# A change to a kernel

A Trainium2 kernel in Tile for eight cores. Each change is traced through the code before it is run; then its result is given, and at the end why.

## The inputs

From the reference program:

~~~python
kernel_name = 'mk_adj_resnorm_d4_adj_r2_aa1e63'
~~~

The reference program's inputs, by name, type and shape, before any split over the cores:

~~~text
x: bfloat16 [2048, 256]
adj: bfloat16 [2048, 2048]
L0_gnn_W: bfloat16 [8, 256, 32]
L0_gnn_b: bfloat16 [8, 32]
L1_gnn_W: bfloat16 [256, 1024]
L1_gnn_a: bfloat16 [4, 512, 1]
L2_gnn_W1: bfloat16 [512, 256]
L2_gnn_b1: bfloat16 [256]
L2_gnn_W2: bfloat16 [512, 256]
L2_gnn_b2: bfloat16 [256]
L3_gnn_W: bfloat16 [256, 256]
~~~

## The kernel

This version passes the check below.

~~~python
import concourse.bass as bass
from concourse import mybir
from concourse.masks import make_identity
BF = mybir.dt.bfloat16
F32 = mybir.dt.float32
ACTF = mybir.ActivationFunctionType
ALU = mybir.AluOpType
ENG = mybir.EngineType
XW = 262
def input_shard_spec():
    return {"adj": (("core_a", "core_b", "hbm"), None)}
def kernel(tc, ins, outs):
    nc = tc.nc
    out = outs[0]
    groups = [list(range(8))]
    x, adj = ins["x"], ins["adj"]
    W0, b0 = ins["L0_gnn_W"], ins["L0_gnn_b"]
    W1, a1 = ins["L1_gnn_W"], ins["L1_gnn_a"]
    W2a, b2a, W2b, b2b = ins["L2_gnn_W1"], ins["L2_gnn_b1"], ins["L2_gnn_W2"], ins["L2_gnn_b2"]
    W3 = ins["L3_gnn_W"]
    with tc.sbuf_pool(name="sb", bufs=1) as sb, tc.sbuf_pool(name="wk", bufs=2) as wk, \
            tc.psum_pool(name="ps", bufs=1) as ps, \
            tc.manual_schedule(engines={ENG.PE, ENG.DVE, ENG.Activation, ENG.Pool}):
        def bank_a(shape, dt=F32):
            return ps.tile(shape, dt, name="pa", tag="a", bufs=4)
        def bank_t(shape, dt=BF):
            return ps.tile(shape, dt, name="pt", tag="t", bufs=2)
        def bank_y():
            return ps.tile([128, 256], F32, name="py", tag="y", bufs=2)
        a16 = sb.tile([16, 128], BF, name="a16")
        W1_sb = [sb.tile([128, 1024], BF, name=f"W1_sb{k}") for k in range(2)]
        adj_sb = [sb.tile([128, 2, 512], BF, name=f"adj_sb{g}") for g in range(4)]
        x_all = [sb.tile([128, 2, 2, 256], BF, name=f"x_all{g}") for g in range(4)]
        x_own = sb.tile([128, 2, 256], BF, name="x_own")
        W0_sb = [sb.tile([128, 8, 32], BF, name=f"W0_sb{k}") for k in range(2)]
        bias = sb.tile([1, 3, 256], BF, name="bias")
        W2a_sb = sb.tile([128, 4, 256], BF, name="W2a_sb")
        W2b_sb = sb.tile([128, 4, 256], BF, name="W2b_sb")
        W3_sb = sb.tile([128, 2, 256], BF, name="W3_sb")
        adjv = adj[:, :].rearrange("(p b) j -> p b j", b=2)
        xv = x[:, :].rearrange("(r p f) d -> p r f d", r=8, p=128)
        nc.sync.dma_start(out=a16[:], in_=a1[:, :, :].flatten().rearrange("(q d) -> q d", d=128))
        for kc in range(2):
            nc.sync.dma_start(out=W1_sb[kc][:], in_=W1[kc * 128:(kc + 1) * 128, :])
        for g in range(4):
            nc.sync.dma_start(out=adj_sb[g][:], in_=adjv[:, :, g * 512:(g + 1) * 512])
            nc.sync.dma_start(out=x_all[g][:], in_=xv[:, 2 * g:2 * g + 2])
        for kc in range(2):
            nc.sync.dma_start(out=W0_sb[kc][:], in_=W0[:, kc * 128:(kc + 1) * 128, :].rearrange("h k e -> k h e"))
        pid = nc.sync.partition_id()
        nc.sync.dma_start(out=x_own[:], in_=x[bass.ds(pid * 256, 256), :].rearrange("(p f) d -> p f d", f=2))
        for n, bsrc in enumerate((b0[:, :].flatten(), b2a[:], b2b[:])):
            nc.sync.dma_start(out=bias[:, n], in_=bsrc.unsqueeze(0))
        nc.scalar.preload_act_table_set("natural_log_exp_and_others")
        ident = sb.tile([128, 128], BF, name="ident")
        make_identity(nc, ident[:])
        junk = sb.tile([128, 512], BF, name="junk")
        nc.vector.memset(junk[:], 0.0)
        ones = sb.tile([128, 128], BF, name="ones")
        nc.vector.memset(ones[:], 1.0)
        eps = sb.tile([128, 1], F32, name="eps")
        nc.vector.memset(eps[:], 1e-5)
        one1 = sb.tile([128, 1], F32, name="one1")
        nc.vector.memset(one1[:], 1.0)
        identp = sb.tile([128, 2, 256], BF, name="identp")
        nc.gpsimd.memset(identp[:], 0.0)
        for b in range(2):
            nc.gpsimd.tensor_copy(identp[:, b, b * 128:(b + 1) * 128], ident[:])
        X32 = [sb.tile([128, 4, XW // 2], F32, name=f"X{b}") for b in range(2)]
        X = [X32[b][:].bitcast(BF) for b in range(2)]
        for b in range(2):
            nc.gpsimd.memset(X[b][:, :, 257:258], 0.0)
        x1 = sb.tile([128, 2, 256], BF, name="x1")
        e2_own = sb.tile([128, 2, 256], BF, name="e2_own")
        e3_own = sb.tile([128, 2, 256], BF, name="e3_own")
        e4_own = sb.tile([128, 2, 256], BF, name="e4_own")
        o_own = sb.tile([128, 2, 256], BF, name="o_own")
        EH32 = [[sb.tile([128, 8, XW // 2], F32, name=f"EH{h}_{b}") for b in range(2)] for h in range(4)]
        EH = [[EH32[h][b][:].bitcast(BF) for b in range(2)] for h in range(4)]
        E2 = [sb.tile([128, 8, 256], BF, name=f"E2_{b}") for b in range(2)]
        E3 = [sb.tile([128, 8, 256], BF, name=f"E3_{b}") for b in range(2)]
        E4 = [sb.tile([128, 8, 256], BF, name=f"E4_{b}") for b in range(2)]
        EO = [sb.tile([128, 8, 256], BF, name=f"EO_{b}") for b in range(2)]
        adjT = sb.tile([128, 16, 2, 128], BF, name="adjT")
        eaT = [[sb.tile([128, 4, 256], BF, name=f"eaT{f}_{q}") for q in range(2)] for f in range(2)]
        def warm(n, width=256):
            pt = bank_t([128, 512], F32)
            for _ in range(n):
                nc.tensor.matmul(pt[:, 0:width], lhsT=junk[:, 0:128], rhs=junk[:, 0:width], start=True, stop=True)
        def exchange(pairs):
            with tc.collective(replica_groups=groups, shared_outs=[o[:] for o, _ in pairs], sems=len(pairs)) as cc:
                for sem, (o, i) in zip(cc.sems, pairs):
                    inc = cc.remote_dma_broadcast_einops(o[:], i, remote_sem=sem, repeat="R p f -> S p R f")
                    cc.wait_inc(sem, inc, acquire=[o[:]])
        def agg_mm(accs, src, n, c, extra):
            for dc in range(2):
                nc.tensor.matmul(accs[dc][:], lhsT=src[:, dc * 128:(dc + 1) * 128],
                                 rhs=adjT[:, c].rearrange("p a i -> p (a i)"),
                                 start=(n == 0 and not extra), stop=(n == 15))
        def evac_agg(accs):
            res = wk.tile([128, 2, 256], BF, name="aggT")
            nc.scalar.copy(res[:, 0], accs[0][:])
            nc.vector.tensor_copy(res[:, 1], accs[1][:])
            return res
        def ln_stats(src):
            st = wk.tile([128, 6], F32, name="st", bufs=4)
            mv = wk.tile([128, 2], F32, name="mv", bufs=4)
            lv = wk.tile([128, 1], F32, name="lv", bufs=4)
            rs = wk.tile([128, 1], F32, name="rs", bufs=4)
            nc.vector.bn_stats(st[:], src)
            nc.vector.bn_aggr(mv[:], st[:])
            nc.scalar.activation(lv[:], mv[:, 1:2], ACTF.Ln, bias=eps[:])
            nc.scalar.activation(rs[:], lv[:], ACTF.Exp, scale=-0.5)
            return mv, rs
        def ln_apply(dst, src, mv, rs):
            nc.vector.tensor_scalar(dst, src, mv[:, 0:1], rs[:], ALU.subtract, ALU.mult)
        def transpose_own(dst, src, b):
            pt = bank_t([128, 2, 128])
            for dc in range(2):
                nc.tensor.transpose(pt[:, dc], src[:, b, dc * 128:(dc + 1) * 128], ident[:])
            nc.vector.tensor_copy(dst[:, :, b * 128:(b + 1) * 128], pt[:])
        warm(12)
        pt = bank_t([128, 16])
        nc.tensor.transpose(pt[:], a16[:], ident[0:16, 0:16])
        aT = sb.tile([128, 16], BF, name="aT")
        nc.vector.tensor_copy(aT[:], pt[:])
        W1T = sb.tile([128, 2, 8, 128], BF, name="W1T")
        for kc in range(2):
            pt = bank_t([128, 8, 128])
            for q in range(8):
                nc.tensor.transpose(pt[:, q], W1_sb[kc][:, q * 128:(q + 1) * 128], ident[:])
            nc.vector.tensor_copy(W1T[:, kc], pt[:])
        pw = bank_a([128, 2, 4, 2])
        for kc in range(2):
            for h in range(4):
                for dc in range(2):
                    nc.tensor.matmul(pw[:, kc, h], lhsT=W1T[:, kc, 2 * h + dc],
                                     rhs=aT[:, 4 * h + dc:4 * h + 4:2], start=(dc == 0), stop=(dc == 1))
        Wa = sb.tile([128, 2, 2, 4], BF, name="Wa")
        nc.vector.tensor_copy(Wa[:], pw[:].rearrange("p c h s -> p c s h"))
        accs = [bank_a([128, 256]) for _ in range(2)]
        def adj_tr(g):
            pt = bank_t([128, 4, 2, 128])
            for c in range(4):
                r, f = (4 * g + c) // 2, c % 2
                for b in range(2):
                    nc.tensor.transpose(pt[:, c, b], adj_sb[g][:, b, (r % 2) * 256 + f:(r % 2) * 256 + 256:2], ident[:])
            nc.vector.tensor_copy(adjT[:, 4 * g:4 * g + 4], pt[:])
        def ea_exp(g):
            for f in range(2):
                nc.scalar.activation(eaT[f][g // 2][:, 2 * (g % 2):2 * (g % 2) + 2],
                                     adjT[:, 4 * g + f:4 * g + 4:2].rearrange("p r a i -> p r (a i)"), ACTF.Exp)
        for g in range(4):
            if g == 0:
                adj_tr(0)
            if g < 3:
                adj_tr(g + 1)
            ea_exp(g)
            for c in range(4 * g, 4 * g + 4):
                agg_mm(accs, x_all[g][:, (c // 2) % 2, c % 2], c, c, False)
        aggT = evac_agg(accs)
        x1T = sb.tile([128, 2, 256], BF, name="x1T")
        ys = []
        for b in range(2):
            y = bank_y()
            ys.append(y)
            nc.tensor.matmul(y[:], lhsT=ident[:], rhs=x_own[:, b], start=True, stop=False)
            nc.tensor.matmul(y[:], lhsT=ones[0:1, :], rhs=bias[:, 0], start=False, stop=False)
            for dc in range(2):
                nc.tensor.matmul(y[:], lhsT=aggT[:, dc, b * 128:(b + 1) * 128],
                                 rhs=W0_sb[dc][:].rearrange("p h e -> p (h e)"), start=False, stop=(dc == 1))
        st = [ln_stats(ys[b][:]) for b in range(2)]
        rb = sb.tile([128, 2, 4], BF, name="rb")
        vp = sb.tile([128, 2, 4], F32, name="vp")
        sdr = sb.tile([128, 2, 8], F32, name="sdr")
        def head_rows(h, b, psd=None):
            ph = bank_a([128, 256])
            for dc in range(2):
                nc.tensor.matmul(ph[:], lhsT=x1T[:, dc, b * 128:(b + 1) * 128],
                                 rhs=W1_sb[dc][:, h * 256:(h + 1) * 256], start=(dc == 0), stop=(dc == 1))
            return ph
        for b in range(2):
            ln_apply(x1[:, b], ys[b][:], *st[b])
            transpose_own(x1T, x1, b)
            psd = bank_t([128, 8], F32)
            for dc in range(2):
                nc.tensor.matmul(psd[:], lhsT=x1T[:, dc, b * 128:(b + 1) * 128],
                                 rhs=Wa[:, dc].rearrange("p s h -> p (s h)"), start=(dc == 0), stop=(dc == 1))
            ph = head_rows(0, b)
            nc.vector.tensor_copy(sdr[:, b], psd[:])
            nc.scalar.activation(vp[:, b], sdr[:, b, 4:8], ACTF.Exp, scale=0.01)
            if b == 0:
                nc.scalar.activation(X[b][:, 0, 0:256], ph[:], ACTF.Copy, scale=vp[:, b, 0:1])
            else:
                nc.vector.tensor_scalar(X[b][:, 0, 0:256], ph[:], vp[:, b, 0:1], None, ALU.mult)
            nc.scalar.activation(X32[b][:, :, 129:130], sdr[:, b, 4:8].unsqueeze(2), ACTF.Exp, scale=0.99)
            nc.vector.tensor_scalar(X[b][:, :, 256:257], vp[:, b].unsqueeze(2), 4.0, None, ALU.mult)
            nc.vector.tensor_copy(X32[b][:, :, 130:131], sdr[:, b, 4:8].unsqueeze(2))
            nc.scalar.activation(rb[:, b], sdr[:, b, 0:4], ACTF.Exp, scale=0.99)
        with tc.collective(replica_groups=groups, shared_outs=[EH32[h][b][:] for h in range(4) for b in range(2)],
                           sems=8) as cc:
            def send(h, b):
                sem = cc.sems[2 * h + b]
                inc = cc.remote_dma_broadcast_einops(EH32[h][b][:], X32[b][:, h], remote_sem=sem, repeat="R p f -> S p R f")
                cc.wait_inc(sem, inc, acquire=[EH32[h][b][:]])
            send(0, 0)
            send(0, 1)
            r_bc = sb.tile([128, 4, 256], BF, name="r_bc")
            for hp in range(2):
                pr = bank_a([128, 2, 256])
                for hh in range(2):
                    for b in range(2):
                        nc.tensor.matmul(pr[:, hh, b * 128:(b + 1) * 128],
                                         lhsT=rb[:, b, 2 * hp + hh:2 * hp + hh + 1].to_broadcast([128, 128]),
                                         rhs=ident[:], start=True, stop=True)
                nc.vector.tensor_copy(r_bc[:, 2 * hp:2 * hp + 2], pr[:])
            for h in range(1, 4):
                for b in range(2):
                    ph = head_rows(h, b)
                    nc.scalar.activation(X[b][:, h, 0:256], ph[:], ACTF.Copy, scale=vp[:, b, h:h + 1])
                    send(h, b)
        for wt, src in ((W2a_sb, W2a), (W2b_sb, W2b), (W3_sb, W3)):
            nc.gpsimd.memset(wt[:, 0, 0:2], 0.0)
            nc.sync.dma_start(out=wt[:], in_=src[:, :].rearrange("(c k) n -> k c n", k=128))
        dg = bank_t([128, 2], F32)
        for b in range(2):
            for c in range(16):
                nc.tensor.matmul(dg[:, b:b + 1], lhsT=adjT[:, c, b], rhs=ones[:, 0:1], start=(c == 0), stop=(c == 15))
        dinv = sb.tile([128, 2], F32, name="dinv")
        nc.scalar.activation(dinv[:], dg[:], ACTF.Ln, bias=one1[:])
        nc.scalar.activation(dinv[:], dinv[:], ACTF.Exp, scale=-0.5)
        y1 = [bank_y() for _ in range(2)]
        for b in range(2):
            nc.tensor.matmul(y1[b][:], lhsT=ident[:], rhs=x1[:, b], start=True, stop=False)
        pend = None
        def finish(pend):
            h, att = pend
            for b in range(2):
                nc.tensor.matmul(y1[b][:], lhsT=ident[:], rhs=att[:, b], start=False, stop=(h == 3))
        for h in range(4):
            po = [bank_a([128, 257]) for _ in range(2)]
            for g in range(4):
                f, r0 = g // 2, (4 * g) % 8
                P = wk.tile([128, 4, 256], BF, name="P", bufs=8)
                for k in range(4):
                    nc.vector.tensor_scalar(P[:, k], r_bc[:, h], EH32[h][f][:, r0 + k, 129:130], 1.0,
                                            ALU.mult, ALU.max)
                nc.vector.tensor_tensor(P[:, 2:4], P[:, 2:4], eaT[f][r0 // 4][:, 2:4], ALU.mult)
                nc.gpsimd.tensor_tensor(P[:, 0:2], P[:, 0:2], eaT[f][r0 // 4][:, 0:2], ALU.mult)
                for k in (2, 3, 0, 1):
                    n = 4 * g + k
                    for b in range(2):
                        nc.tensor.matmul(po[b][:], lhsT=P[:, k, b * 128:(b + 1) * 128],
                                         rhs=EH[h][f][:, r0 + k, 0:257], start=(n == 2), stop=(n == 13))
                if g == 2 and pend is not None:
                    finish(pend)
            att = wk.tile([128, 2, 256], BF, name="att")
            for b in range(2):
                rz = wk.tile([128, 1], F32, name="rz", bufs=4)
                nc.scalar.activation(rz[:], po[b][:, 256:257], ACTF.Ln)
                nc.scalar.activation(rz[:], rz[:], ACTF.Exp, scale=-1.0)
                nc.scalar.activation(att[:, b], po[b][:, 0:256], ACTF.Copy, scale=rz[:])
            pend = (h, att)
        finish(pend)
        x2f = sb.tile([128, 2, 256], F32, name="x2f")
        st = [ln_stats(y1[b][:]) for b in range(2)]
        for b in range(2):
            ln_apply(e2_own[:, b], y1[b][:], *st[b])
        exchange([(E2[0], e2_own[:, 0]), (E2[1], e2_own[:, 1])])
        for b in range(2):
            nc.vector.tensor_copy(x2f[:, b], e2_own[:, b])
        order = [(f, r) for f in range(2) for r in range(8)]
        x2T = sb.tile([128, 2, 256], BF, name="x2T")
        for b in range(2):
            transpose_own(x2T, e2_own, b)
        warm(20)
        accs = [bank_a([128, 256]) for _ in range(2)]
        ys = [bank_y() for _ in range(2)]
        for b in range(2):
            nc.tensor.matmul(ys[b][:], lhsT=ones[0:1, :], rhs=bias[:, 1], start=True, stop=False)
            for dc in range(2):
                nc.tensor.matmul(ys[b][:], lhsT=x2T[:, dc, b * 128:(b + 1) * 128], rhs=W2a_sb[:, dc], start=False, stop=False)
        for n, (f, r) in enumerate(order):
            agg_mm(accs, E2[f][:, r], n, 2 * r + f, False)
        aggT = evac_agg(accs)
        xh = sb.tile([128, 2, 256], F32, name="xh")
        for b in range(2):
            for dc in range(2):
                nc.tensor.matmul(ys[b][:], lhsT=aggT[:, dc, b * 128:(b + 1) * 128], rhs=W2a_sb[:, 2 + dc], start=False, stop=(dc == 1))
        nc.scalar.activation(e3_own[:, 0], ys[0][:], ACTF.Relu)
        nc.vector.tensor_scalar(e3_own[:, 1], ys[1][:], 0.0, None, ALU.max)
        exchange([(E3[0], e3_own[:, 0]), (E3[1], e3_own[:, 1])])
        hT = sb.tile([128, 2, 256], BF, name="hT")
        for b in range(2):
            transpose_own(hT, e3_own, b)
            nc.vector.tensor_tensor(xh[:, b], e3_own[:, b], x2f[:, b], ALU.add)
        warm(20)
        accs = [bank_a([128, 256]) for _ in range(2)]
        ys = [bank_y() for _ in range(2)]
        for b in range(2):
            nc.tensor.matmul(ys[b][:], lhsT=ones[0:1, :], rhs=bias[:, 2], start=True, stop=False)
            for dc in range(2):
                nc.tensor.matmul(ys[b][:], lhsT=hT[:, dc, b * 128:(b + 1) * 128], rhs=W2b_sb[:, dc], start=False, stop=False)
        for n, (f, r) in enumerate(order):
            agg_mm(accs, E3[f][:, r], n, 2 * r + f, False)
        aggT = evac_agg(accs)
        x3f = sb.tile([128, 2, 256], F32, name="x3f")
        y3 = [wk.tile([128, 256], F32, name="y3") for _ in range(2)]
        st = []
        for b in range(2):
            for dc in range(2):
                nc.tensor.matmul(ys[b][:], lhsT=aggT[:, dc, b * 128:(b + 1) * 128], rhs=W2b_sb[:, 2 + dc], start=False, stop=(dc == 1))
            nc.vector.scalar_tensor_tensor(y3[b][:], ys[b][:], 0.0, xh[:, b], ALU.max, ALU.add)
            st.append(ln_stats(y3[b][:]))
        for b in range(2):
            rd = wk.tile([128, 1], F32, name="rd")
            nc.vector.tensor_tensor(rd[:], st[b][1][:], dinv[:, b:b + 1], ALU.mult)
            ln_apply(e4_own[:, b], y3[b][:], st[b][0], rd)
        exchange([(E4[0], e4_own[:, 0]), (E4[1], e4_own[:, 1])])
        for b in range(2):
            ln_apply(x3f[:, b], y3[b][:], *st[b])
        accs = [bank_a([128, 256]) for _ in range(2)]
        for b in range(2):
            for dc in range(2):
                nc.tensor.matmul(accs[dc][:], lhsT=e4_own[:, b, dc * 128:(dc + 1) * 128], rhs=identp[:, b],
                                 start=(b == 0), stop=False)
        warm(20)
        for n, (f, r) in enumerate(order):
            agg_mm(accs, E4[f][:, r], n, 2 * r + f, True)
        aggT = evac_agg(accs)
        st, y4 = [], []
        for b in range(2):
            y = bank_y()
            for dc in range(2):
                nc.tensor.matmul(y[:], lhsT=aggT[:, dc, b * 128:(b + 1) * 128], rhs=W3_sb[:, dc], start=(dc == 0), stop=(dc == 1))
            z = wk.tile([128, 256], F32, name="z")
            nc.scalar.activation(z[:], y[:], ACTF.Relu, scale=dinv[:, b:b + 1])
            y4.append(wk.tile([128, 256], F32, name="y4"))
            nc.vector.tensor_tensor(y4[b][:], z[:], x3f[:, b], ALU.add)
            st.append(ln_stats(y4[b][:]))
        for b in range(2):
            ln_apply(o_own[:, b], y4[b][:], *st[b])
        exchange([(EO[0], o_own[:, 0]), (EO[1], o_own[:, 1])])
        ov = out[:, :].rearrange("(r p f) d -> p r f d", r=8, p=128)
        for b in range(2):
            nc.sync.dma_start(out=ov[:, :, b], in_=EO[b][:])
~~~

## The check

Each version is built for the chip and then run in the instruction-level simulator with its race detector on. The run must end, and the outputs must be finite and agree with the reference within bounds. A version can fail by a data race, a semaphore race, a deadlock, NaN or inf, wrong values, a read of memory that it has not written, or a refusal by the build. The simulator fills memory that was never written with NaN and refuses most reads of bytes that still belong to an earlier tile. Tile gives a tile its slot at its first write; tiles of one tag take their slots in the order in which the code first writes them, while other ready work may be reordered; a deadlock over slots is found when the kernel is built. The race detector takes semaphore waits and drains, with what follows from them, as order. Queue order serves between TensorE's matmuls and transposes, except in the row-tile case below; on another engine it does not order a compute instruction's write after an earlier compute instruction's read, whatever the distance. It also counts as data races, when nothing orders them, two engines on one PSUM bank and 32-partition quadrant, reads included; two matmuls from different row tiles of one tiling mode into one bank and quadrant; and two Pool instructions in which different Q7 cores both read or both write the same 16 partitions, the cores being counted from each operand's start partition. A wait on an engine's compute instruction covers its earlier compute instructions. Most reads of SBUF or PSUM bytes last written under another tensor's name are refused, padding included.

## Change 1, to the kernel above

~~~diff
--- before.py
+++ after.py
@@ -6,7 +6,8 @@
 ACTF = mybir.ActivationFunctionType
 ALU = mybir.AluOpType
 ENG = mybir.EngineType
-XW = 262
+XW = 264
+CL = 20.0
 def input_shard_spec():
     return {"adj": (("core_a", "core_b", "hbm"), None)}
 def kernel(tc, ins, outs):
@@ -66,17 +67,25 @@
         nc.gpsimd.memset(identp[:], 0.0)
         for b in range(2):
             nc.gpsimd.tensor_copy(identp[:, b, b * 128:(b + 1) * 128], ident[:])
-        X32 = [sb.tile([128, 4, XW // 2], F32, name=f"X{b}") for b in range(2)]
-        X = [X32[b][:].bitcast(BF) for b in range(2)]
-        for b in range(2):
-            nc.gpsimd.memset(X[b][:, :, 257:258], 0.0)
-        x1 = sb.tile([128, 2, 256], BF, name="x1")
+        X1 = sb.tile([128, 2, 258], BF, name="X1")
+        nc.gpsimd.memset(X1[:, :, 256:257], 4.0)
+        nc.gpsimd.memset(X1[:, :, 257:258], 0.0)
+        x1 = X1[:, :, 0:256]
+        D32 = [sb.tile([128, 8], F32, name=f"D{b}") for b in range(2)]
+        ED = [sb.tile([128, 8, 8], F32, name=f"ED{b}") for b in range(2)]
+        E1 = [sb.tile([128, 8, 258], BF, name=f"E1_{b}") for b in range(2)]
+        X32 = [None] + [sb.tile([128, 2, XW // 2], F32, name=f"X{h}") for h in range(1, 4)]
+        X = [None] + [X32[h][:].bitcast(BF) for h in range(1, 4)]
+        EH32 = [None] + [sb.tile([128, 8, 2, XW // 2], F32, name=f"EH{h}") for h in range(1, 4)]
+        EH = [None] + [EH32[h][:].bitcast(BF) for h in range(1, 4)]
+        for h in range(1, 4):
+            nc.gpsimd.memset(X[h][:, :, 257:258], 0.0)
+        for b in range(2):
+            nc.gpsimd.memset(D32[b][:], 0.0)
         e2_own = sb.tile([128, 2, 256], BF, name="e2_own")
         e3_own = sb.tile([128, 2, 256], BF, name="e3_own")
         e4_own = sb.tile([128, 2, 256], BF, name="e4_own")
         o_own = sb.tile([128, 2, 256], BF, name="o_own")
-        EH32 = [[sb.tile([128, 8, XW // 2], F32, name=f"EH{h}_{b}") for b in range(2)] for h in range(4)]
-        EH = [[EH32[h][b][:].bitcast(BF) for b in range(2)] for h in range(4)]
         E2 = [sb.tile([128, 8, 256], BF, name=f"E2_{b}") for b in range(2)]
         E3 = [sb.tile([128, 8, 256], BF, name=f"E3_{b}") for b in range(2)]
         E4 = [sb.tile([128, 8, 256], BF, name=f"E4_{b}") for b in range(2)]
@@ -170,55 +179,60 @@
                 nc.tensor.matmul(y[:], lhsT=aggT[:, dc, b * 128:(b + 1) * 128],
                                  rhs=W0_sb[dc][:].rearrange("p h e -> p (h e)"), start=False, stop=(dc == 1))
         st = [ln_stats(ys[b][:]) for b in range(2)]
-        rb = sb.tile([128, 2, 4], BF, name="rb")
         vp = sb.tile([128, 2, 4], F32, name="vp")
         sdr = sb.tile([128, 2, 8], F32, name="sdr")
-        def head_rows(h, b, psd=None):
-            ph = bank_a([128, 256])
-            for dc in range(2):
-                nc.tensor.matmul(ph[:], lhsT=x1T[:, dc, b * 128:(b + 1) * 128],
-                                 rhs=W1_sb[dc][:, h * 256:(h + 1) * 256], start=(dc == 0), stop=(dc == 1))
-            return ph
-        for b in range(2):
-            ln_apply(x1[:, b], ys[b][:], *st[b])
-            transpose_own(x1T, x1, b)
-            psd = bank_t([128, 8], F32)
-            for dc in range(2):
-                nc.tensor.matmul(psd[:], lhsT=x1T[:, dc, b * 128:(b + 1) * 128],
-                                 rhs=Wa[:, dc].rearrange("p s h -> p (s h)"), start=(dc == 0), stop=(dc == 1))
-            ph = head_rows(0, b)
-            nc.vector.tensor_copy(sdr[:, b], psd[:])
-            nc.scalar.activation(vp[:, b], sdr[:, b, 4:8], ACTF.Exp, scale=0.01)
-            if b == 0:
-                nc.scalar.activation(X[b][:, 0, 0:256], ph[:], ACTF.Copy, scale=vp[:, b, 0:1])
-            else:
-                nc.vector.tensor_scalar(X[b][:, 0, 0:256], ph[:], vp[:, b, 0:1], None, ALU.mult)
-            nc.scalar.activation(X32[b][:, :, 129:130], sdr[:, b, 4:8].unsqueeze(2), ACTF.Exp, scale=0.99)
-            nc.vector.tensor_scalar(X[b][:, :, 256:257], vp[:, b].unsqueeze(2), 4.0, None, ALU.mult)
-            nc.vector.tensor_copy(X32[b][:, :, 130:131], sdr[:, b, 4:8].unsqueeze(2))
-            nc.scalar.activation(rb[:, b], sdr[:, b, 0:4], ACTF.Exp, scale=0.99)
-        with tc.collective(replica_groups=groups, shared_outs=[EH32[h][b][:] for h in range(4) for b in range(2)],
-                           sems=8) as cc:
-            def send(h, b):
-                sem = cc.sems[2 * h + b]
-                inc = cc.remote_dma_broadcast_einops(EH32[h][b][:], X32[b][:, h], remote_sem=sem, repeat="R p f -> S p R f")
-                cc.wait_inc(sem, inc, acquire=[EH32[h][b][:]])
-            send(0, 0)
-            send(0, 1)
-            r_bc = sb.tile([128, 4, 256], BF, name="r_bc")
+        sdc = sb.tile([128, 2, 8], F32, name="sdc")
+        s99 = sb.tile([128, 2, 4], F32, name="s99")
+        shl = sb.tile([128, 2, 2, 4], BF, name="shl")
+        r_bc = sb.tile([128, 4, 256], BF, name="r_bc")
+        s_bc = sb.tile([128, 4, 256], F32, name="s_bc")
+        with tc.collective(replica_groups=groups, shared_outs=[t[:] for t in (*E1, *ED, *EH32[1:])], sems=7) as cc:
+            def send(k, dst, src):
+                inc = cc.remote_dma_broadcast_einops(dst, src, remote_sem=cc.sems[k], repeat="R p f -> S p R f")
+                cc.wait_inc(cc.sems[k], inc, acquire=[dst])
+            for b in range(2):
+                ln_apply(x1[:, b], ys[b][:], *st[b])
+                send(2 * b, E1[b][:], X1[:, b])
+                transpose_own(x1T, x1, b)
+                psd = bank_t([128, 8], F32)
+                for dc in range(2):
+                    nc.tensor.matmul(psd[:], lhsT=x1T[:, dc, b * 128:(b + 1) * 128],
+                                     rhs=Wa[:, dc].rearrange("p s h -> p (s h)"), start=(dc == 0), stop=(dc == 1))
+                nc.vector.tensor_scalar(sdc[:, b], psd[:], CL, -CL, ALU.min, ALU.max)
+                nc.scalar.activation(vp[:, b], sdc[:, b, 4:8], ACTF.Exp, scale=0.01)
+                nc.scalar.activation(D32[b][:, 0:1], sdc[:, b, 4:5], ACTF.Exp)
+                nc.vector.tensor_scalar(D32[b][:, 2:3], sdc[:, b, 4:5], 0.99, None, ALU.mult)
+                nc.vector.tensor_scalar(D32[b][:, 3:4], sdc[:, b, 4:5], 0.01, None, ALU.mult)
+                nc.vector.tensor_copy(sdr[:, b], psd[:])
+                nc.vector.tensor_copy(D32[b][:, 4:5], sdr[:, b, 4:5])
+                nc.vector.tensor_copy(D32[b][:, 1:2], vp[:, b, 0:1])
+                send(2 * b + 1, ED[b][:], D32[b][:])
+                nc.vector.tensor_scalar(s99[:, b], sdc[:, b, 0:4], 0.99, None, ALU.mult)
+                nc.vector.tensor_copy(shl[:, b, 0], s99[:, b])
+                nc.vector.tensor_tensor(shl[:, b, 1], s99[:, b], shl[:, b, 0], ALU.subtract)
             for hp in range(2):
                 pr = bank_a([128, 2, 256])
                 for hh in range(2):
                     for b in range(2):
-                        nc.tensor.matmul(pr[:, hh, b * 128:(b + 1) * 128],
-                                         lhsT=rb[:, b, 2 * hp + hh:2 * hp + hh + 1].to_broadcast([128, 128]),
-                                         rhs=ident[:], start=True, stop=True)
-                nc.vector.tensor_copy(r_bc[:, 2 * hp:2 * hp + 2], pr[:])
+                        for lo in range(2):
+                            nc.tensor.matmul(pr[:, hh, b * 128:(b + 1) * 128],
+                                             lhsT=shl[:, b, lo, 2 * hp + hh:2 * hp + hh + 1].to_broadcast([128, 128]),
+                                             rhs=ident[:], start=(lo == 0), stop=(lo == 1))
+                nc.scalar.activation(r_bc[:, 2 * hp:2 * hp + 2], pr[:], ACTF.Exp)
+                nc.vector.tensor_copy(s_bc[:, 2 * hp:2 * hp + 2], pr[:])
             for h in range(1, 4):
                 for b in range(2):
-                    ph = head_rows(h, b)
-                    nc.scalar.activation(X[b][:, h, 0:256], ph[:], ACTF.Copy, scale=vp[:, b, h:h + 1])
-                    send(h, b)
+                    ph = bank_a([128, 256])
+                    for dc in range(2):
+                        nc.tensor.matmul(ph[:], lhsT=x1T[:, dc, b * 128:(b + 1) * 128],
+                                         rhs=W1_sb[dc][:, h * 256:(h + 1) * 256], start=(dc == 0), stop=(dc == 1))
+                    nc.scalar.activation(X[h][:, b, 0:256], ph[:], ACTF.Copy, scale=vp[:, b, h:h + 1])
+                for b in range(2):
+                    nc.gpsimd.tensor_scalar(X[h][:, b, 256:257], vp[:, b, h:h + 1], 4.0, None, ALU.mult)
+                    nc.scalar.activation(X32[h][:, b, 129:130], sdc[:, b, 4 + h:5 + h], ACTF.Exp, scale=0.99)
+                    nc.gpsimd.tensor_copy(X32[h][:, b, 130:131], sdr[:, b, 4 + h:5 + h])
+                    nc.gpsimd.tensor_scalar(X32[h][:, b, 131:132], sdc[:, b, 4 + h:5 + h], 0.99, None, ALU.mult)
+                send(3 + h, EH32[h][:].rearrange("p r f c -> p r (f c)"), X32[h][:].rearrange("p f c -> p (f c)"))
         for wt, src in ((W2a_sb, W2a), (W2b_sb, W2b), (W3_sb, W3)):
             nc.gpsimd.memset(wt[:, 0, 0:2], 0.0)
             nc.sync.dma_start(out=wt[:], in_=src[:, :].rearrange("(c k) n -> k c n", k=128))
@@ -232,36 +246,66 @@
         y1 = [bank_y() for _ in range(2)]
         for b in range(2):
             nc.tensor.matmul(y1[b][:], lhsT=ident[:], rhs=x1[:, b], start=True, stop=False)
-        pend = None
-        def finish(pend):
-            h, att = pend
+        def att_mm(h, po, P, k, f, r, n):
             for b in range(2):
-                nc.tensor.matmul(y1[b][:], lhsT=ident[:], rhs=att[:, b], start=False, stop=(h == 3))
+                nc.tensor.matmul(po[b][:], lhsT=P[:, k, b * 128:(b + 1) * 128],
+                                 rhs=E1[f][:, r, 0:257] if h == 0 else EH[h][:, r, f, 0:257],
+                                 start=(n == 0), stop=(n == 15))
+        def tail_mm(h, att):
+            for b in range(2):
+                if h == 0:
+                    attT = wk.tile([128, 2, 128], BF, name="attT")
+                    pt = bank_t([128, 2, 128])
+                    for dc in range(2):
+                        nc.tensor.transpose(pt[:, dc], att[:, b, dc * 128:(dc + 1) * 128], ident[:])
+                    nc.scalar.copy(attT[:], pt[:])
+                    for dc in range(2):
+                        nc.tensor.matmul(y1[b][:], lhsT=attT[:, dc], rhs=W1_sb[dc][:, 0:256], start=False, stop=False)
+                else:
+                    nc.tensor.matmul(y1[b][:], lhsT=ident[:], rhs=att[:, b], start=False, stop=(h == 3))
+        pend = []
+        cnt = 0
         for h in range(4):
             po = [bank_a([128, 257]) for _ in range(2)]
+            late = None
+            n = 0
             for g in range(4):
                 f, r0 = g // 2, (4 * g) % 8
                 P = wk.tile([128, 4, 256], BF, name="P", bufs=8)
-                for k in range(4):
-                    nc.vector.tensor_scalar(P[:, k], r_bc[:, h], EH32[h][f][:, r0 + k, 129:130], 1.0,
-                                            ALU.mult, ALU.max)
-                nc.vector.tensor_tensor(P[:, 2:4], P[:, 2:4], eaT[f][r0 // 4][:, 2:4], ALU.mult)
-                nc.gpsimd.tensor_tensor(P[:, 0:2], P[:, 0:2], eaT[f][r0 // 4][:, 0:2], ALU.mult)
+                npool = 0 if (h == 0 and g < 2) else 2
                 for k in (2, 3, 0, 1):
-                    n = 4 * g + k
-                    for b in range(2):
-                        nc.tensor.matmul(po[b][:], lhsT=P[:, k, b * 128:(b + 1) * 128],
-                                         rhs=EH[h][f][:, r0 + k, 0:257], start=(n == 2), stop=(n == 13))
-                if g == 2 and pend is not None:
-                    finish(pend)
+                    r = r0 + k
+                    if k == 1 and g < 3 and h > 0:
+                        tmp = wk.tile([128, 256], F32, name="tmp", bufs=4)
+                        nc.scalar.activation(tmp[:], s_bc[:, h], ACTF.Relu, bias=EH32[h][:, r, f, 131:132])
+                        nc.scalar.activation(P[:, k], tmp[:], ACTF.Exp)
+                    elif h == 0:
+                        nc.vector.tensor_scalar(P[:, k], r_bc[:, h], ED[f][:, r, 0:1], ED[f][:, r, 1:2], ALU.mult, ALU.max)
+                    else:
+                        nc.vector.tensor_scalar(P[:, k], r_bc[:, h], EH32[h][:, r, f, 129:130], 1.0, ALU.mult, ALU.max)
+                    if k == 3:
+                        nc.vector.tensor_tensor(P[:, 2:4], P[:, 2:4], eaT[f][r0 // 4][:, 2:4], ALU.mult)
+                (nc.gpsimd if npool else nc.vector).tensor_tensor(P[:, 0:2], P[:, 0:2], eaT[f][r0 // 4][:, 0:2], ALU.mult)
+                for k in (2, 3):
+                    att_mm(h, po, P, k, f, r0 + k, n)
+                    n += 1
+                if late is not None:
+                    for k in (0, 1):
+                        att_mm(h, po, late[0], k, late[1], late[2] + k, n)
+                        n += 1
+                late = (P, f, r0)
+                if g == 2 and pend:
+                    tail_mm(*pend.pop())
+            for k in (0, 1):
+                att_mm(h, po, late[0], k, late[1], late[2] + k, n)
+                n += 1
             att = wk.tile([128, 2, 256], BF, name="att")
             for b in range(2):
                 rz = wk.tile([128, 1], F32, name="rz", bufs=4)
-                nc.scalar.activation(rz[:], po[b][:, 256:257], ACTF.Ln)
-                nc.scalar.activation(rz[:], rz[:], ACTF.Exp, scale=-1.0)
+                nc.vector.reciprocal(rz[:], po[b][:, 256:257])
                 nc.scalar.activation(att[:, b], po[b][:, 0:256], ACTF.Copy, scale=rz[:])
-            pend = (h, att)
-        finish(pend)
+            pend.append((h, att))
+        tail_mm(*pend.pop())
         x2f = sb.tile([128, 2, 256], F32, name="x2f")
         st = [ln_stats(y1[b][:]) for b in range(2)]
         for b in range(2):
~~~

### Trace

1. The hunks, in order.
 - Constants: `XW` goes from 262 to 264 and `CL = 20.0` is new.
 - Buffers: `X1` [128,2,258] with `x1` as its 0:256 view; `D32`, `ED`, `E1`; `X32`, `X`, `EH32`, `EH` re-laid per head 1 to 3, with b inside. Pool memsets are added.
 - First collective: 7 sems instead of 8. It sends x1 and a scalar tile per b, then one send per head 1..3. `rb` and `head_rows` go; `sdc`, `s99`, `shl`, `s_bc` come. `r_bc` becomes an Exp of `pr`.
 - Attention loop: head 0 uses `E1`/`ED` and is projected afterwards in `tail_mm` through `attT` and a "t" bank. Some P rows come from ScalarE through `tmp`. Matmuls of k 0,1 trail by one g. `reciprocal` replaces Ln/Exp.

2. Are all the bytes that the sends read written first? `X1[:, b]` has 258 columns: 0:256 by `ln_apply(x1[:, b], ...)`, 256 by the memset of 4.0, 257 by the memset of 0.0. `D32[b]` is memset whole, then columns 0 to 4 are rewritten. `X32[h]` has 132 words per b: words 0..127 by the `ACTF.Copy` into `X[h][:, b, 0:256]`; word 128 by bf16 columns 256 (Pool `tensor_scalar`) and 257 (memset); words 129, 130, 131 by the ScalarE Exp and two Pool instructions. 132 words, all covered, and the bitcast keeps the tensor name.

3. Do destinations and semaphores match? `send(2 * b, E1[b])` and `send(2 * b + 1, ED[b])` use indices 0,1,2,3; `send(3 + h, ...)` uses 4,5,6. Seven sems are requested and each index is used once, so no wait can be met by another send. `shared_outs` lists two E1, two ED and three EH32, each a destination once. `"p r f c -> p r (f c)"` merges contiguous dims: 2*132 = 264 words, equal to the source's `(f c)`. `acquire=[dst]` names the tensors that the loop reads. All cores run the same send order, and no send needs data received by an earlier one, so peers cannot block in a cycle.

4. Does the head algebra hold? With slope 0.01, exp(leaky(s+d)) is exp(0.01s) * exp(0.01d) * max(exp(0.99(s+d)),1), and exp(0.01s) cancels in the normalisation. Heads 1..3 carry vp = exp(0.01d) in X; P is max(r*exp(0.99d),1). The ScalarE form Relu(s_bc + word 131), with word 131 = 0.99d, then Exp, is the same number. For head 0 the rows are unscaled x1, and P = max(r * exp(d), exp(0.01d)) from ED columns 0 and 1. That is exp(0.01d) times the same maximum. Column 256 is 4.0 there and 4*vp for the others, so each head is divided by 4. Projection by `W1_sb[dc][:, 0:256]` after the weighted mean is linear and commutes with it.

5. Can the values overflow or be altered by the clamp? s and d are held to ±20, so r*exp(d) is at most about e^39.8, inside bf16 range; the adjacency factor was there before. The column 256 sum is positive since every P is positive, so the reciprocal is finite. The clamp would change values only for projections beyond 20 after a layer norm. The weights' scale is not printed, so this stays a small residual risk. The hi/lo pair in `shl` keeps s to about 16 bits, better than the former bf16 `rb`.

6. Do the `pr` accumulations destroy each other? Each 128-column region runs lo=0 with start, then lo=1, before the next region starts. A start clears bits over the whole bank and not data, as the Trainium skill's PSUM page says. A finished region keeps its sum, and region four's lo=1 still finds its own bit set. `pr` is 2*256*4 = 2048 bytes, one bank.

7. `pr` is read by two engines: `nc.scalar.activation(r_bc..., pr[:], ACTF.Exp)` and `nc.vector.tensor_copy(s_bc..., pr[:])`. Are they simultaneous readers of one bank in all four quadrants? The check counts that as a race, and the data dependencies alone give read-read no order. They are the same tile, however, and Tile's bank tracker serializes any same-bank pair from two engines within a tensor; manual scheduling fixes order but Tile still makes the semaphores. The second reader waits for the first.

8. `po[b]` is also read by VectorE (`reciprocal`) and ScalarE (`att`). Here ScalarE takes `scale=rz[:]`, so the data dependency orders them, and the other b has its own bank.

9. Matmul counts per head. g=0: n 0,1 for k 2,3. g=1: n 2,3, then g0's k 0,1 as 4,5. g=2: 6,7 and 8,9. g=3: 10,11 and 12,13. After the loop: 14,15. Start falls at n==0 and stop at 15, 16 chunks in all. `late` carries (P, f, r0) of its own g: for g=2, f=1 and r0=0; for g=3, r0=4. `E1[f][:, r, 0:257]` and `EH[h][:, r, f, 0:257]` pick the right neighbour rows.

10. Slots. "a" has four: two `pr`, six `ph`, then po pairs; each has its readers on DVE or ScalarE before the fourth successor. "t": per b one pt and one psd, two slots; psd is released by the `sdr` copy ahead of the next b's. In `tail_mm` for head 0 two pt are taken after `dg`, read by `nc.scalar.copy`. "y": ys are last read in `ln_apply` for b=1, before y1 starts. P holds at most the current, the late one and run-ahead, out of 8. `tmp` is consumed by the next ScalarE instruction.

11. Is there a cycle among in-order queues? At h=1, g=2, PE transposes att0 after matmuls that need P of g 0..2 of head 1. ScalarE's part of those P stands before its `attT` copy, and att0 stands before all of head 1 on ScalarE. VectorE's reciprocal for head 0 precedes head 1 and needs only head 0's matmuls. Every wait points to earlier text.

12. y1: identity start, two head-0 matmuls per b, then heads 1..3 with stop at 3. `pend` is popped at g==2 of heads 1..3 and once at the end, so all four are added. Each y1 has its own bank, so no other start clears its bits.

13. Operand legality. Pool touches only SBUF (among others `vp`, `sdr`, `sdc`, X tiles, P, eaT), all starting at partition 0, so each core keeps its own 16 partitions. The two pointer scalars in the head-0 `tensor_scalar` are both fp32. Row starts of 516 and 1056 bytes satisfy element alignment. Relu is filler in every table set according to the ScalarE page of the Trainium skill.

14. Space: EH shrinks by about 8 KiB, while E1, `s_bc`, `tmp` and `attT` add about 17 KiB. Growth is near 9 KiB on a total of roughly 160 KiB, far below 208 KiB.

15. Weighing: no step found a fault. The riskiest new access is the double read of `pr`, closed by the same-bank serialization within a tensor. What remains is whether the collective helper accepts the small ED rows and the four-dimensional `shared_outs`, and the clamp at 20. The forecast is that the version passes.

Verdict before the run: it passes the check (chance of passing: 81 in 100).

### Result

The version deadlocked.

~~~text
concourse.bass_interp.DeadlockException: Deadlock detected!
Tile X1_169 (needed by I-175, InstMemset from kernel.py::82) is waiting for a slot of tag 'X1' (without tag= or offset=, a tile's tag is its name) of pool 'sb' (bufs=1); all of that tag's slots are held by X1_160.
If the tiles on a line above must be live at the same time, raise bufs= for their tag or give some of them another tag.
Core 0, ins I-176, InstMemset from kernel.py::82 deadlocked waiting for instruction I-175, InstMemset from kernel.py::82 to start in instruction I-176
Core 0, ins I-177, InstMemset from kernel.py::82 deadlocked waiting for instruction I-176, InstMemset from kernel.py::82 to start in instruction I-177
Core 0, ins I-178, InstMemset from kernel.py::84 deadlocked waiting for instruction I-177, InstMemset from kernel.py::82 to start in instruction I-178
Core 0, ins I-179, InstMemset from kernel.py::84 deadlocked waiting for instruction I-178, InstMemset from kernel.py::84 to start in instruction I-179
Core 0, ins I-374, InstRemoteDMABroadcastHostgenTriggerAnt from kernel.py::189 deadlocked waiting for instruction I-179, InstMemset from kernel.py::84 to start in instruction I-374
Core 0, ins I-375, InstRegisterAlu from kernel.py::189 deadlocked waiting for instruction I-374, InstRemoteDMABroadcastHostgenTriggerAnt from kernel.py::189 to start in instruction I-375
Core 0, ins I-377, InstRemoteDMABroadcastHostgenTriggerAnt from kernel.py::191 deadlocked waiting for instruction I-374, InstRemoteDMABroadcastHostgenTriggerAnt from kernel.py::189 to complete in instruction I-377
Core 0, ins I-377, InstRemoteDMABroadcastHostgenTriggerAnt from kernel.py::191 deadlocked waiting for instruction I-375, InstRegisterAlu from kernel.py::189 to start in instruction I-377
Core 0, ins I-378, InstRemoteWaitInc from kernel.py::192 deadlocked waiting for instruction I-377, InstRemoteDMABroadcastHostgenTriggerAnt from kernel.py::191 to complete in instruction I-378
Core 0, ins I-378, InstRemoteWaitIn
~~~

## Trying a fix

The message says that X1_169, needed by the memset I-175, waits for the one slot of tag 'X1' in pool sb, held by X1_160. Both tiles carry the name X1: the new X1 = sb.tile([128, 2, 258], BF, name="X1"), and X32[1], whose name=f"X{h}" gives X1 for h = 1. X1_160 takes the slot with its memset of 4.0. It is still needed by ln_apply, the x1 sends and the y1 matmuls. The Pool queue must first pass I-175, and the triggers I-374 and I-377 stand behind it, so the slot cannot be freed. The printed message is cut at I-378. Both tiles must be live together, so each needs its own slot. Renaming the single X1 tile is the smallest cure. The names of D, ED, E1, EH and X2, X3 collide with no other printed name.

~~~diff
--- before.py
+++ after.py
@@ -68,5 +68,5 @@
         for b in range(2):
             nc.gpsimd.tensor_copy(identp[:, b, b * 128:(b + 1) * 128], ident[:])
-        X1 = sb.tile([128, 2, 258], BF, name="X1")
+        X1 = sb.tile([128, 2, 258], BF, name="x1_ext")
         nc.gpsimd.memset(X1[:, :, 256:257], 4.0)
         nc.gpsimd.memset(X1[:, :, 257:258], 0.0)
~~~

With its own tag the x1 tile no longer holds the slot of X32[1], so I-175 can start and the Pool queue reaches its sends. The extra slot costs 1056 bytes per partition on a total near 162 KiB, below 208 KiB. The deadlock stopped the check early, so the double read of pr, the clamp at 20 and the small ED sends are untested. Their orders and values look sound from the code, so passing is the likelier outcome. Chance of passing: 82 in 100.

The patched version passed the check.

The run confirms that the name clash was the fault and that no second one hid behind it for this check; the patched version was not run on a chip. The rename cures the fault: the x1 tile gets a slot of its own. It adds no wait and gives up no part of the change, only the space of one more small tile in `sb`. No other printed place needs mending. The try's total near 162 KiB is that of the kernel before change 1; with the change it is near 171 KiB, still below 208 KiB.

## Why change 1 failed

A tile given neither `tag=` nor `offset=` takes its name as its tag, as the message itself says, and tiles of one tag share that tag's `bufs` slots. With `bufs=1` the second tile gets the slot only after the last use of the first. Here that last use stands later in the code than the second tile's first write, and some of the uses queue behind that write. Before the change the names were `X0`, `X1` and lower-case `x1`, all distinct, so no tile waited for another.

On a chip. The build stops while the instructions are being ordered, so no program exists and nothing reaches a chip.

The trace in hindsight. Step 10 went wrong. It counted slots for "a", "t", "y", P and `tmp`, and never compared the names of the new `sb` tiles, which carry no `tag=`. Step 1 listed `X1` and `X32` without expanding the f-string. Step 2's count of the bytes is right, but of names it checked only that a bitcast keeps its own. Putting h=1 into the printed f-string would have shown the clash. Step 11's "Every wait points to earlier text" looked only at the attention loop, and fails for the `X[h]` memset at h=1.

Step 6's order of `lo` holds. So do step 5's "e^39.8", which is 0.99*20+20, and step 4's "each head is divided by 4". Step 14's growth of near 9 KiB holds too.

To carry over. When a change adds or renames tiles without `tag=` or `offset=`, expand every f-string name over its loop and check that no more tiles of one tag must be live at once than the tag has `bufs`; in a `bufs=1` pool that is one, unless the tiles pass a `bufs=` of their own.
